# A change to a kernel

A Trainium2 kernel in raw Bass. Each change is traced through the code before it is run; then its result is given, and at the end why.

## The inputs

From the reference program:

~~~python
kernel_name = 'mk_adaln_ffn_d2_seqx_r4_cb9d26'
~~~

The reference program's inputs, by name, type and shape:

~~~text
x: float32 [4, 512, 256]
cond_8: float32 [4, 8]
L0_cond_weight: float32 [8, 256, 256]
L0_cond_mask: float32 [256, 256]
L0_cond_bias: float32 [256]
L0_ffn_router_w: float32 [8, 256]
L0_ffn_expert_weights: float32 [8, 256, 256]
L1_cond_W_base: float32 [256, 256]
L1_cond_b_base: float32 [256]
L1_cond_As: float32 [8, 16, 256]
L1_cond_Bs: float32 [8, 256, 16]
L1_ffn_gate_w: float32 [256, 8]
L1_ffn_exp_gate: float32 [8, 256, 352]
L1_ffn_exp_up: float32 [8, 256, 352]
L1_ffn_exp_down: float32 [8, 352, 256]
L1_ffn_sh_gate: float32 [2, 256, 352]
L1_ffn_sh_up: float32 [2, 256, 352]
L1_ffn_sh_down: float32 [2, 352, 256]
~~~

## The kernel

This version passes the check below. Parts that the changes do not touch are left out, as marked.

~~~python
from contextlib import ExitStack
import concourse.bass as bass
from concourse import mybir
ALU = mybir.AluOpType
ACT = mybir.ActivationFunctionType
AX = mybir.AxisListType
F32 = mybir.dt.float32
F16 = mybir.dt.float16
I32 = mybir.dt.int32
P = 128
HI, LO = 0, 1
PASSES = ((HI, HI), (LO, HI), (HI, LO))
SWB = 64.0
SH0 = SWB
SX = 8.0
SW = 64.0
# ... lines 17 to 22 left out
def build_program(nc, small, xT, x, wc, mask, w0, wbase, lora_a, lora_b, w1, out):
    B, _, KT, S = xT.shape
    D = KT * P
    N = B * S
    GH = wc.shape[0]
    TQ = wc.shape[3]
    Q = P // TQ
    E = 2 * w0.shape[0]
    NT = N // P
    TPB = S // P
    PAIRS = E // 2
    PW = 2 * D
    NP, _, PIECE = w1.shape
    FT = 3
    NEXP = E + 2
    FLAT = NP * PIECE
    WE = FLAT // NEXP
    F = (WE - FT * D) // (2 * KT)
    FS = [min(P, F - P * f) for f in range(FT)]
    SHARED = NEXP - E
    SHARES = 8
    K_TOP = 2
    HALF = P // 2
    TILES = ((N * K_TOP + E * (HALF - 1)) // HALF + 1) // 2
    FULL = (N * K_TOP // HALF - E) // 2
    OWNERS = FULL + 2 * (TILES - FULL)
    PAD = E
    MIXED = TILES - FULL
    CYCLE = TILES // (MIXED + 1)
# ... lines 52 to 54 left out
    REST = SF % P
    ST = SF // P + 1
# ... lines 57 to 65 left out
    ROW = 2 * D
    DUMMY = 3 * P
    ENTRIES = K_TOP * NT
    token_store = nc.dram_tensor("token_store", (N, ROW), F16).ap()
    results = nc.dram_tensor("results", (DUMMY + K_TOP * N, D), F32).ap()
    with ExitStack() as ctx:
# ... lines 72 to 95 left out
        ident16 = sb("ident16", [P, P], F16)
        before = sb("before", [P, P], F16)
        ones16 = sb("ones16", [P, P], F16)
        lane16 = sb("lane16", [P, P], F16)
        tile16 = sb("tile16", [P, TILES], F16)
        order16 = sb("order16", [P, ENTRIES], F16)
        lane = sb("lane", [P, 1], F32)
        dummy = sb("spare", [P, TILES], F32)
        slot_hi = sb("slot_hi", [P, ENTRIES], F32)
        slot_lo = sb("slot_lo", [P, ENTRIES], F32)
        inv = sb("inv", [P, 2, TILES], F32)
        row_f = sb("row_f", [P, TILES], F32)
        aux_f = sb("aux_f", [P, TILES], F32)
        row_in = sb("row_in", [P, TILES], I32)
        row_out = sb("row_out", [P, TILES], I32)
        rank_e = sb("rank_e", [P, E], F32)
        tile_no = sb("tile_no", [1, OWNERS, 2 * E], F32)
        t1 = sb("t1", [P, NT, E], F32)
        t2 = sb("t2", [P, NT, E], F32)
        lg = sb("lg", [P, NT, E], F32)
        ex = sb("ex", [P, NT, E], F32)
        oh1 = sb("oh1", [P, NT, E], F32)
        oh2 = sb("oh2", [P, NT, E], F32)
        coef = sb("coef", [P, NT, E], F32)
        sel16 = sb("sel16", [P, 2 * NT, E], F16)
        st = sb("st", [P, 9, NT], F32)
        M1, K1, M2, SUM, S2, REC, BIAS, W1, W2 = (st[:, i, :] for i in range(9))
# ... lines 123 to 154 left out
        rows = sb("rows", [P, 2, ROW], F16)
# ... lines 156 to 161 left out
        hot_lo = yg0[:].rearrange("p k t d -> p (k t d)").bitcast(F16).rearrange("p (n m) -> p n m", n=ENTRIES)
        hot_hi = wls[:].rearrange("p b a k d -> p (b a k d)")[:, 0:ENTRIES * 2 * TILES].rearrange(
            "p (n a i) -> p n a i", n=ENTRIES, a=2)
# ... lines 165 to 172 left out
        bank = [ctx.enter_context(nc.psum_tensor(f"bank{i}", [P, 512], F32)) for i in range(8)]
        bank16 = [b[:].bitcast(F16) for b in bank]
        names = (
# ... lines 176 to 204 left out
            "s_pclo",
# ... lines 206 to 212 left out
            "s_wlf",
            "s_wlhi",
            "s_wllo",
            "s_tr",
            "s_trhi",
            "s_trlo",
            "s_rt",
            "s_rows",
            "s_sel",
            "s_rank",
            "s_idx",
# ... lines 224 to 229 stand in the diff
            "s_gu",
            "s_sil",
            "s_prod",
            "s_ahi",
            "s_alo",
            "s_dn",
            "s_acc",
            "s_own_gu",
            "s_own_dn",
            "s_ra",
            "s_rx",
# ... lines 241 to 255 left out
        sm = {n: sem(n) for n in names}
# ... lines 257 to 260 left out
        s_piece = [sem(f"s_piece{c}") for c in range(NP)]
        s_row = [sem(f"s_row{c}") for c in range(2)]
        s_put = [sem(f"s_put{c}") for c in range(2)]
        s_yg = [[sem(f"s_yg{c}{k}") for k in range(K_TOP)] for c in range(B)]
        PARTS = [slice(0, TPB), slice(TPB, 2 * TPB), slice(2 * TPB, NT)]
        LORA = {1: 0, 2: 1, 4: 2, 6: 3}
        ALL = slice(0, NT)
# ... lines 268 to 283 left out
        def turned():
            return bank[6][:, 0:2 * D].rearrange("p (t k n) -> p t k n", t=2, k=KT)
        def known(i):
            return not isinstance(i, int) or 0 <= i < TILES
        def again(i):
            return not isinstance(i, int) or i >= 2
        def mixed(i):
            return i % CYCLE == 2 and i < MIXED * CYCLE
        def slot_tile(i):
            return FULL + i // CYCLE if mixed(i) else i - min((i + 1) // CYCLE, MIXED)
        def owner(i):
# ... lines 295 to 301 stand in the diff
            with eng.Fori(0, pairs) as j:
                step(j * 2 + 3, 1)
# ... lines 304 to 311 stand in the diff
            for k in range(KT):
                for h in range(GH):
                    sp.dma_start(wc_in[:, h, k], wc[h, k]).then_inc(s_wc[h * KT + k], 16)
            sp.dma_start(mask_in[:], mask).then_inc(sm["s_mask"], 16)
            def load_x(c):
                sp.dma_start(x_in[c], xT[c]).then_inc(s_xin[c], 16)
            def load_w0(j):
                sp.dma_start(w0_in[j], w0[j]).then_inc(s_w0in[j], 16)
            load_x(0)
            load_x(1)
            load_w0(0)
# ... lines 323 to 339 left out
            for i in range(NP):
                if i >= 2:
                    sp.wait_ge(sm["s_pclo"], i - 1)
# ... lines 343 to 349 left out
            sp.wait_ge(sm["s_pclo"], NP)
            for n in range(MIXED):
                at = nc.values_load_multi_w_load_instructions(
                    te[0:1, FULL + 2 * n + 1:FULL + 2 * n + 2], engines=(nc.sync.engine,), min_val=SHARED * WE,
                    max_val=(NEXP - 1) * WE,
                    skip_runtime_bounds_check_because="the table's entries are clamped where it is made")[1][0]
# ... lines 356 to 361 left out
            sp.wait_ge(s_put[0], 16 * ((TILES + 1) // 2))
            sp.wait_ge(s_put[1], 16 * (TILES // 2))
# ... lines 364 to 378 left out
        def _(pool):
            done = [0]
            def link(ins):
                done[0] += 1
                ins.then_inc(sm["s_pool"], 1)
                pool.wait_ge(sm["s_pool"], done[0])
# ... lines 385 to 387 left out
            nc.gpsimd.iota(lane16[:], [[1, P]], base=0, channel_multiplier=0, allow_small_or_imprecise_dtypes=True)
            nc.gpsimd.iota(tile16[:], [[1, TILES]], base=0, channel_multiplier=0,
                           allow_small_or_imprecise_dtypes=True)
            nc.gpsimd.iota(order16[:], [[1, ENTRIES]], base=DUMMY // P, channel_multiplier=0,
# ... lines 392 to 405 left out
            nc.gpsimd.affine_select(out=ident16[:], in_=ones16[:], compare_op=ALU.is_equal, fill=0.0, base=0,
# ... lines 407 to 409 left out
            for j in range(PAIRS):
                pool.wait_ge(sm["s_w0sc"], j + 1)
                for k in range(KT):
                    for n in range(PW // P):
                        at = slice(j * PW + n * P, j * PW + (n + 1) * P)
                        ins = nc.gpsimd.tensor_tensor(w0s[:, LO, k, at], w0_in[j][:, k, n * P:(n + 1) * P],
                                                      w0s[:, HI, k, at], ALU.subtract)
                ins.then_inc(sm["s_w0lo"], 1)
            for i in range(NP):
                pool.wait_ge(sm["s_pcsc"], i + 1)
                for n in range(SHARES):
                    part = slice(n * PIECE // SHARES, (n + 1) * PIECE // SHARES)
# ... lines 422 to 427 stand in the diff
                if i >= 2:
                    pool.wait_ge(sm["s_ra"], i - 1)
                pool.indirect_dma_start(rows[:, i % 2], None, token_store,
                                        bass.IndirectOffsetOnAxis(row_in[:, slot_tile(i):slot_tile(i) + 1], 0)
                                        ).then_inc(s_row[i % 2], 16)
            def put(i):
                pool.wait_ge(sm["s_ry"], i + 1)
                pool.indirect_dma_start(results,
                                        bass.IndirectOffsetOnAxis(row_out[:, slot_tile(i):slot_tile(i) + 1], 0),
                                        yb[:, i % 2], None).then_inc(s_put[i % 2], 16)
            for s in range(-4, TILES + 1):
                if known(s + 4):
                    fetch(s + 4)
                if known(s - 1):
                    put(s - 1)
        @block.scalar
        def _(act):
# ... lines 445 to 451 left out
            def w0_hi(j):
                act.wait_ge(s_w0in[j], 16)
                nc.scalar.activation(w0s[:, HI, :, j * PW:(j + 1) * PW], w0_in[j], ACT.Copy,
                                     scale=SW).then_inc(sm["s_w0hi"], 1)
            def w0_scaled(j):
                act.wait_ge(sm["s_w0hi"], j + 1)
                nc.scalar.activation(w0_in[j], w0_in[j], ACT.Copy, scale=SW).then_inc(sm["s_w0sc"], 1)
            act.wait_ge(sm["s_pool"], 2)
            nc.scalar.activation(exp_warm[:], ident[0:1, 0:1], ACT.Exp)
            act.wait_ge(sm["s_small"], 16)
            nc.scalar.activation(rs[:, :, :, HI], rin, ACT.Copy, scale=SW).then_inc(sm["s_rsp"], 1)
            def exps(n, tiles, scale):
                act.wait_ge(sm["s_exq"], n + 1)
                nc.scalar.activation(ex[:, tiles], ex[:, tiles], ACT.Exp, scale=scale).then_inc(sm["s_exp"], 1)
            h_hi(0, 0)
            w0_hi(0)
# ... lines 468 to 475 stand in the diff
            h_hi(0, 3)
            w0_hi(3)
            w0_scaled(3)
            act.wait_ge(s_x1[0], 16)
            def add_bias(t):
                nc.scalar.activation(x1[:, t], x1[:, t], ACT.Identity, bias=BIAS[:, t:t + 1]).then_inc(sm["s_bias"], 1)
            def tr_hi(m):
                act.wait_ge(sm["s_tr"], m + 1)
                nc.scalar.activation(xs[:, 2 * m:2 * m + 2, HI], turned(), ACT.Copy, scale=SX).then_inc(sm["s_trhi"], 1)
            def copy_rows(c, tiles=(0, TPB - 1)):
                for t in range(c * TPB + tiles[0], c * TPB + tiles[1] + 1):
                    act.wait_ge(sm["s_rt"], t + 1)
                    nc.scalar.activation(xrow[:, t], bank16[4 + t % 2][:, 0:2 * D],
                                         ACT.Copy).then_inc(sm["s_rows"], 1)
            def split_piece(i):
                act.wait_ge(s_piece[i], 16)
                nc.scalar.activation(w1s[:, HI, i * PIECE:(i + 1) * PIECE], piece[:, i % 2], ACT.Copy,
                                     scale=SW).then_inc(sm["s_pchi"], 1)
                act.wait_ge(sm["s_pchi"], i + 1)
                nc.scalar.activation(piece[:, i % 2], piece[:, i % 2], ACT.Copy, scale=SW).then_inc(sm["s_pcsc"], 1)
# ... lines 496 to 501 left out
            nc.scalar.activation(las[:, HI], la[:], ACT.Copy, scale=SW).then_inc(sm["s_lahi"], 1)
# ... lines 503 to 509 left out
            for m in range(TWO):
                if m in (1, 3):
                    exps((m + 1) // 2, PARTS[(m + 1) // 2], 1.0 / (SH0 * SW))
# ... lines 513 to 547 left out
            def shared_act(i):
# ... lines 549 to 556 left out
                nc.scalar.activation(sil[0:M, p], gate, ACT.Silu, scale=1.0 / (SH1 * SW)).then_inc(sm["s_sil"], 1)
                if i == EARLY + 1:
                    step(TILES, TILES % 2)
# ... lines 560 to 571 left out
            for i in range(EARLY):
                shared_act(i)
                if i == ST + 1:
                    exps(3, ALL, 1.0 / (SH1 * SW))
            def step(s, par):
                i, q = s + 1, 1 - par
                if known(i):
                    act.wait_ge(sm["s_rg"], i + 1)
                    if again(i):
                        act.wait_ge(sm["s_rprod"], i - 1)
                    nc.scalar.activation(sil[:, q, 0:F], bank[2 * q][:, 0:F], ACT.Silu,
                                         scale=1.0 / (SH1 * SW)).then_inc(sm["s_rsil"], 1)
                    act.wait_ge(sm["s_rprod"], i + 1)
                    if again(i):
# ... lines 586 to 588 left out
                if known(i):
                    act.wait_ge(sm["s_rd"], i + 1)
                    if again(i):
                        act.wait_ge(s_put[q], landed(i - 2, q))
                    nc.scalar.activation(yb[:, q], bank[6 + q][:, 0:D], ACT.Copy).then_inc(sm["s_ry"], 1)
            act.wait_ge(sm["s_prod"], EARLY)
            run_tiles(act, step, 1)
            act.wait_ge(sm["s_rprod"], TILES)
# ... lines 597 to 603 left out
        def _(dve):
            done = [0]
            def link(ins):
                done[0] += 1
                ins.then_inc(sm["s_dve"], 1)
                dve.wait_ge(sm["s_dve"], done[0])
            def h_lo(layer, c):
                for o in range(KT):
                    i = layer * B * KT + c * KT + o
                    dve.wait_ge(sm["s_hhi"], i + 1)
                    nc.vector.scalar_tensor_tensor(hs[:, LO, o, c * S:(c + 1) * S], h_bank(i)[:],
                                                   b_sc[:, layer, o:o + 1], hs[:, HI, o, c * S:(c + 1) * S],
                                                   ALU.add, ALU.subtract).then_inc(sm["s_hlo"], 1)
# ... lines 617 to 622 left out
            link(nc.vector.tensor_reduce(stack[:], ident[:].rearrange("p (q m) -> p m q", m=Q), AX.X, ALU.add))
# ... lines 624 to 627 left out
            nc.vector.tensor_scalar(b_sc[:, 0], b_in[:, 0], SH0, None, ALU.mult)
# ... lines 629 to 632 left out
            nc.vector.scalar_tensor_tensor(parts[:, :, LO], rin.rearrange("p l k e -> p (l k) e"), SW,
# ... lines 634 to 638 left out
            def each(a, tiles):
                return a[:, tiles].unsqueeze(2).to_broadcast([P, tiles.stop - tiles.start, E])
            def per_expert(a):
                return a.unsqueeze(1).to_broadcast([P, NT, E])
            def top(src, best, onehot, tiles):
                h = tiles.stop - tiles.start
                link(nc.vector.tensor_reduce(best[:, tiles], src, AX.X, ALU.max))
                link(nc.vector.tensor_tensor(t1[:, tiles], src, each(best, tiles), ALU.is_equal))
                link(nc.vector.tensor_tensor(t1[:, tiles], t1[:, tiles],
                                             rank_e[:].unsqueeze(1).to_broadcast([P, h, E]), ALU.mult))
                link(nc.vector.tensor_reduce(K1[:, tiles], t1[:, tiles], AX.X, ALU.max))
                link(nc.vector.tensor_tensor(onehot[:, tiles], t1[:, tiles], each(K1, tiles), ALU.is_equal))
            def largest(tiles):
                top(lg[:, tiles], M1, oh1, tiles)
                nc.vector.tensor_tensor(ex[:, tiles], lg[:, tiles], each(M1, tiles),
                                        ALU.subtract).then_inc(sm["s_exq"], 1)
            def second(tiles):
                link(nc.vector.scalar_tensor_tensor(t2[:, tiles], oh1[:, tiles], -FAR, lg[:, tiles], ALU.mult, ALU.add))
                top(t2[:, tiles], M2, oh2, tiles)
# ... lines 658 to 671 stand in the diff
                nc.vector.scalar_tensor_tensor(BIAS[:, tiles], S2[:, tiles], SH0 * SW, SUM[:, tiles], ALU.mult,
                                               ALU.mult).then_inc(sm["s_r0"], 1)
            def take_logits(layer, part, tiles):
                dve.wait_ge(sm["s_log"], 5 if layer else part + 1)
                at = bank[6 + layer][:, 2 * tiles.start * E:2 * tiles.stop * E].rearrange("p (t a e) -> p t e a", a=2, e=E)
                nc.vector.tensor_reduce(lg[:, tiles], at, AX.X, ALU.add).then_inc(sm["s_lg"], 1)
                dve.wait_ge(sm["s_lg"], 3 * layer + part + 1)
            dve.wait_ge(sm["s_const"], 1)
            take_logits(0, 0, PARTS[0])
            h_lo(0, 1)
            largest(PARTS[0])
            second(PARTS[0])
            shares0(0, PARTS[0])
# ... lines 685 to 695 left out
            def wl_sum(b):
# ... lines 697 to 699 left out
                nc.vector.scalar_tensor_tensor(wl[:, b % 2], lora_bank(b)[:], 1.0 / SW, wb_in[:], ALU.mult,
                                               ALU.add).then_inc(sm["s_wlf"], 1)
# ... lines 702 to 705 left out
            for m in range(TWO):
# ... lines 707 to 710 left out
                for j in range(PAIRS):
                    n = 2 * (m * PAIRS + j)
                    for h in range(2):
                        e = 2 * j + h
                        for a in range(2):
                            t = 2 * m + a
                            if h == 0:
                                dve.wait_ge(sm["s_ffn"], n + a + 1)
                            if e:
                                dve.wait_ge(sm["s_comb"], 2 * n + 2 * h + a - 1)
                            nc.vector.scalar_tensor_tensor(x1[:, t], bank[(n + a) % 4][:, h * D:(h + 1) * D],
                                                           coef[:, t, e:e + 1], x1[:, t], ALU.mult,
# ... lines 723 to 728 stand in the diff
                                                       ALU.subtract).then_inc(sm["s_lalo"], 1)
                        lora_scaled(0)
# ... lines 731 to 736 stand in the diff
                        wl_sum(LORA[m])
                    if j == 2 and m >= 1:
                        tr_lo(m - 1)
                if m in LORA:
                    wl_lo(LORA[m])
                if m in (3, 5):
                    lora_scaled((m + 1) // 2)
                if m == 0:
                    take_logits(0, 1, PARTS[1])
                    take_logits(0, 2, PARTS[2])
# ... lines 747 to 766 stand in the diff
                dve.wait_ge(sm["s_rank"], 1)
                link(nc.vector.tensor_scalar(cnt[:], bank[6][:, NT * E:NT * E + E], float(HALF - 1), None, ALU.add))
                nc.vector.tensor_scalar(whole[:], cnt[:], 7, None, ALU.arith_shift_right)
                link(nc.vector.tensor_scalar(cnt[:], cnt[:], 6, None, ALU.arith_shift_right))
                nc.vector.tensor_scalar(scan[:, 0, PAD:PAD + E], whole[:], 2.0, None, ALU.mult)
                link(nc.vector.scalar_tensor_tensor(scan[:, 0, PAD + E:], whole[:], -2.0, cnt[:], ALU.mult, ALU.add))
                for a, b, d in ((0, 1, 1), (1, 2, 2), (2, 1, 4), (1, 2, 8)):
                    link(nc.vector.tensor_tensor(scan[:, b, PAD:], scan[:, a, PAD:], scan[:, a, PAD - d:PAD - d + 2 * E],
                                                 ALU.add))
            def jumps(step):
                rank = bank[6][:, 0:NT * E].rearrange("p (t e) -> p t e", t=NT)
                if step == 0:
                    nc.vector.tensor_scalar(room[:], whole[:], float(P), None, ALU.mult)
# ... lines 780 to 782 left out
                    link(nc.vector.scalar_tensor_tensor(jump[:], jump[:], float(HALF), room[:], ALU.mult,
                                                        ALU.subtract))
                if step == 1:
                    nc.vector.scalar_tensor_tensor(t2[:], per_expert(base[:, 0]), float(HALF), rank, ALU.mult, ALU.add)
                    link(nc.vector.tensor_tensor(t1[:], rank, per_expert(room[:]), ALU.is_ge))
                    link(nc.vector.tensor_tensor(t1[:], t1[:], per_expert(jump[:]), ALU.mult))
                    nc.vector.tensor_tensor(t2[:], t2[:], t1[:], ALU.add).then_inc(sm["s_ranked"], 1)
                    dve.wait_ge(sm["s_ranked"], 1)
            def slots(step):
                if step == 0:
                    link(nc.vector.tensor_tensor(t1[:], oh1[:], t2[:], ALU.mult))
                    link(nc.vector.tensor_reduce(W1, t1[:], AX.X, ALU.add))
                if step == 1:
                    link(nc.vector.tensor_tensor(t1[:], oh2[:], t2[:], ALU.mult))
                    link(nc.vector.tensor_reduce(W2, t1[:], AX.X, ALU.add))
# ... lines 798 to 805 stand in the diff
                    nc.vector.tensor_scalar(hot_lo[:, n], lane16[:], slot_lo[:, n:n + 1], None, ALU.is_equal)
            def hot_tiles(step, part=0):
                n = slice(part * NT, (part + 1) * NT)
                shape = [P, NT, TILES]
                if step == 0:
                    nc.vector.tensor_tensor(hot_hi[:, n, 1], tile16[:].unsqueeze(1).to_broadcast(shape),
                                            slot_hi[:, n].unsqueeze(2).to_broadcast(shape),
                                            ALU.is_equal).then_inc(sm["s_even"], 1)
                if step == 1:
                    dve.wait_ge(sm["s_even"], 2)
                    nc.vector.tensor_scalar(hot_hi[:, :, 0], hot_hi[:, :, 1], lane[:, 0:1], None,
                                            ALU.mult).then_inc(sm["s_even"], 1)
                if step == 2:
                    dve.wait_ge(sm["s_even"], 3)
                    nc.vector.tensor_tensor(hot_hi[:, n, 1], hot_hi[:, n, 1],
                                            order16[:, n].unsqueeze(2).to_broadcast(shape),
                                            ALU.mult).then_inc(sm["s_hot"], 1)
            def slot_tokens():
                dve.wait_ge(sm["s_inv"], 1)
                nc.vector.tensor_copy(inv[:].rearrange("p a i -> p (a i)"), bank[7][:, 0:2 * TILES]
                                      ).then_inc(sm["s_taken"], 1)
                dve.wait_ge(sm["s_taken"], 1)
                link(nc.vector.scalar_tensor_tensor(row_f[:], inv[:, 1], float(P), inv[:, 0], ALU.mult, ALU.add))
                link(nc.vector.scalar_tensor_tensor(aux_f[:], inv[:, 1], 0.0, dummy[:], ALU.is_equal, ALU.mult))
                link(nc.vector.tensor_tensor(row_out[:], row_f[:], aux_f[:], ALU.add))
                link(nc.vector.tensor_scalar(aux_f[:], inv[:, 1], DUMMY // P + NT - 0.5, -float(N), ALU.is_gt, ALU.mult))
                link(nc.vector.scalar_tensor_tensor(row_f[:], row_f[:], -float(DUMMY), aux_f[:], ALU.add, ALU.add))
                nc.vector.tensor_scalar(row_in[:], row_f[:], 0.0, None, ALU.max).then_inc(sm["s_rowid"], 1)
            def tile_experts(step):
                if step == 0:
# ... lines 836 to 839 left out
                if step == 1:
                    link(nc.vector.tensor_reduce(tef[:], tile_no[:], AX.X, ALU.add))
                    return
                link(nc.vector.tensor_scalar(odd[:], tef[:], E - 0.5, -float(E * WE), ALU.is_gt, ALU.mult))
                link(nc.vector.tensor_scalar(tef[:], tef[:], float(2 * E - 1), float(WE), ALU.min, ALU.mult))
                link(nc.vector.tensor_tensor(tef[:], tef[:], odd[:], ALU.add))
                link(nc.vector.tensor_scalar(te[:], tef[:], float(SHARED * WE), None, ALU.add))
# ... lines 847 to 854 left out
            def combine(n, part=range(TPB)):
# ... lines 856 to 860 left out
                if n in DIRECT:
                    dve.wait_ge(sm["s_w1"], 1)
                    dve.wait_ge(s_yg[c][k], 16)
                    for q in part:
                        t = c * TPB + q
                        ins = nc.vector.scalar_tensor_tensor(x1[:, t], yg[c][:, k, q], (W1, W2)[k][:, t:t + 1],
                                                             x1[:, t], ALU.mult, ALU.add)
                else:
                    dve.wait_ge(sm["s_scaled"], SCALED.index(n) * TPB + part[-1] + 1)
                    tiles = slice(c * TPB + part[0], c * TPB + part[-1] + 1)
                    ins = nc.vector.tensor_tensor(x1[:, tiles], x1[:, tiles], yg[c][:, k, part[0]:part[-1] + 1], ALU.add)
                if part[-1] == TPB - 1:
                    ins.then_inc(sm["s_cmb"], 1)
            def shared_dve(i, between=None):
# ... lines 875 to 881 left out
                nc.vector.scalar_tensor_tensor(prod[0:M, p], up, SA / (SH1 * SW), sil[0:M, p], ALU.mult,
# ... lines 883 to 885 left out
                if between is not None:
                    between()
                dve.wait_ge(sm["s_ahi"], i + 1)
                low = acts[:, c % 2, f, LO] if f < ST - 1 else acts[REST:2 * REST, c % 2, f, HI]
                nc.vector.tensor_tensor(low, prod[0:M, p], acts[0:M, c % 2, f, HI],
                                        ALU.subtract).then_inc(sm["s_alo"], 1)
            def first_rows():
                for i in range(2):
                    dve.wait_ge(sm["s_ra"], i + 1)
                    nc.vector.tensor_copy(rT[:, i].rearrange("p a k n -> p (a k n)").bitcast(F32),
                                          bank[2 * i][:, 0:D]).then_inc(sm["s_rx"], 1)
            def accumulate(c):
                if c == B - 1:
# ... lines 899 to 913 stand in the diff
                        combine(0, range(TPB // 2, TPB))
            tr_lo(TWO - 1)
# ... lines 916 to 922 stand in the diff
            for i in range(EARLY):
                shared_dve(i, between.get(i))
                if i == 2:
                    largest(ALL)
                if i == 5:
                    jumps(0)
                    jumps(1)
                if i == 6:
                    slots(1)
                if i == 13:
                    slot_tokens()
                if i in DOWN:
                    accumulate(DOWN[i])
            def step(s, par):
                i, q = s - 1, 1 - par
                if known(i):
                    dve.wait_ge(sm["s_rc"], i + 1)
                    if again(i):
# ... lines 941 to 947 left out
                if known(i) and again(i):
                    dve.wait_ge(sm["s_ra"], i + 1)
                    dve.wait_ge(sm["s_ru"], i - 1)
                    nc.vector.tensor_copy(rT[:, par].rearrange("p a k n -> p (a k n)").bitcast(F32),
                                          bank[4][:, 0:D]).then_inc(sm["s_rx"], 1)
                i = s + 1
                if known(i):
                    dve.wait_ge(sm["s_ru"], i + 1)
                    dve.wait_ge(sm["s_rsil"], i + 1)
                    nc.vector.scalar_tensor_tensor(prod[:, q, 0:F], bank[2 * q + 1][:, 0:F], SA / (SH1 * SW),
                                                   sil[:, q, 0:F], ALU.mult, ALU.mult).then_inc(sm["s_rprod"], 1)
                    dve.wait_ge(sm["s_rhi"], i + 1)
# ... lines 960 to 966 stand in the diff
                shared_dve(i, (lambda: combine(n, range(TPB // 2))) if i > 3 * ST else None)
                if i > 3 * ST:
                    combine(n, range(TPB // 2, TPB))
                if i in DOWN:
                    accumulate(DOWN[i])
                if i == 3 * ST:
                    combine(1)
            for n in range(FIRST_SUM + B * ST - 3 * ST - 1, B * K_TOP):
                combine(n)
            accumulate(B - 1)
        @block.tensor
        def _(pe):
            def group(out_ap, terms, s=None):
                for i, (l, r) in enumerate(terms):
                    mm = nc.tensor.matmul(out_ap, l, r, start=(i == 0), stop=(i == len(terms) - 1))
                if s is not None:
                    mm.then_inc(sm[s], 1)
                return mm
            def pair(outs, upper, lower, s):
                for i in range(len(upper)):
                    for out_ap, terms in zip(outs, (upper, lower)):
                        l, r = terms[i]
                        mm = nc.tensor.matmul(out_ap, l, r, start=(i == 0), stop=(i == len(terms) - 1))
                mm.then_inc(sm[s], 1)
# ... lines 991 to 996 left out
            for k in range(KT):
                for h in range(GH):
                    pe.wait_ge(s_wc[h * KT + k], 16)
                    for b in range(B):
                        for q in range(TQ):
                            mm = nc.tensor.matmul(bank[b][q * Q:(q + 1) * Q, k * D:(k + 1) * D], mix[:, h * B + b],
                                                  wc_in[:, h, k, q], start=(h == 0), stop=(h == GH - 1))
                        if h == GH - 1 and k == KT - 1:
                            mm.then_inc(sm["s_mixed"], 1)
# ... lines 1006 to 1019 left out
            def logits(layer, c):
                pe.wait_ge(sm["s_hlo"], (layer * B + c + 1) * KT)
                for t in range(c * TPB, (c + 1) * TPB):
                    mm = group(bank[6 + layer][:, 2 * t * E:2 * (t + 1) * E],
                               [(hs[:, a, k, t * P:(t + 1) * P], rs[:, layer, k].rearrange("p a e -> p (a e)"))
                                for k in range(KT) for a in (HI, LO)])
                if c % 2 == 1 or (layer == 0 and c == 0):
                    mm.then_inc(sm["s_log"], 1)
# ... lines 1028 to 1035 left out
            def lora(b):
# ... lines 1037 to 1043 left out
                for k in range(KT):
                    mm = group(lora_bank(b)[:, k * D:(k + 1) * D],
                               [(las[:, x, k * P:(k + 1) * P], lbw[:, b % 2, y]) for x, y in PASSES])
                mm.then_inc(sm["s_lora"], 1)
            def transposes(m):
# ... lines 1049 to 1054 left out
                for a in range(2):
                    for k in range(KT):
                        o = (a * KT + k) * P
                        mm = nc.tensor.transpose(bank[6][:, o:o + P], x1[:, 2 * m + a, k * P:(k + 1) * P], ident[:])
                mm.then_inc(sm["s_tr"], 1)
            def token_rows(c, tiles):
                for t in range(c * TPB + tiles[0], c * TPB + tiles[1] + 1):
                    if t >= c * TPB + 2:
                        pe.wait_ge(sm["s_rows"], t - 1)
                    for a in range(2):
                        for k in range(KT):
                            o = (a * KT + k) * P
                            mm = nc.tensor.transpose(bank16[4 + t % 2][:, o:o + P], hs[:, a, k, t * P:(t + 1) * P],
                                                     ident16[:])
                    mm.then_inc(sm["s_rt"], 1)
# ... lines 1070 to 1105 left out
            def first_rows(i):
                pe.wait_ge(s_row[i % 2], landed(i, i % 2))
                pe.wait_ge(sm["s_prod"], EARLY - 1 + i)
                for a in range(2):
                    for k in range(KT):
                        o = (a * KT + k) * P
                        mm = nc.tensor.transpose(bank16[2 * i][:, o:o + P], rows[:, i % 2, o:o + P], ident16[:])
                mm.then_inc(sm["s_ra"], 1)
            def down(c, parts=(range(ST),)):
                for part in parts:
                    pe.wait_ge(sm["s_alo"], c * ST + part[-1] + 1)
                    for q in range(TPB):
# ... lines 1118 to 1129 left out
                        for f in part:
                            for n, (a, b) in enumerate(DOWN_PASSES[f]):
                                mm = nc.tensor.matmul(bank[4 + q][:, 0:D],
                                                      acts[:, c % 2, f, a, q * P:(q + 1) * P], w_dn(b, f),
                                                      start=(f == 0 and n == 0), stop=(f == ST - 1 and n == 1))
                        if part[-1] == ST - 1:
                            mm.then_inc(sm["s_dn"], 1)
            def gate_up(i, between=None):
                c, f, p = i // ST, i % ST, side(i)
                if i == 0:
                    pe.wait_ge(sm["s_pclo"], -(-SHARED * WE // PIECE))
# ... lines 1141 to 1144 left out
                for g in range(2 if f < ST - 1 else 1):
                    if g and between is not None:
                        transposes(between)
                    mm = group(bank[2 * p + g][0:P if f < ST - 1 else 2 * REST],
                               [(w_gu(a, k, g, f), hs[:, b, k, c * S:(c + 1) * S])
                                for k in range(KT) for a, b in PASSES])
                mm.then_inc(sm["s_gu"], 1)
            def ranks():
                pe.wait_ge(sm["s_sel"], 1)
                sel = sel16[:].rearrange("p t e -> p (t e)")
                nc.tensor.matmul(bank[6][:, 0:NT * E], before[:], sel[:, NT * E:], start=True, stop=False)
                for d in range(1, NT):
                    nc.tensor.matmul(bank[6][:, 0:NT * E], ones16[:], sel[:, (NT - d) * E:(2 * NT - d) * E],
                                     start=False, stop=(d == NT - 1))
                for t in range(NT, 2 * NT):
                    mm = nc.tensor.matmul(bank[6][:, NT * E:NT * E + E], ones16[:], sel[:, t * E:(t + 1) * E],
                                          start=(t == NT), stop=(t == 2 * NT - 1))
# ... lines 1162 to 1167 stand in the diff
                                          hot_hi[:, n].rearrange("p a i -> p (a i)"),
                                          start=(n == 0), stop=(n == ENTRIES - 1))
                mm.then_inc(sm["s_inv"], 1)
            def experts(ap):
                return nc.values_load_multi_w_load_instructions(
                    ap, engines=(nc.tensor.engine,), min_val=SHARED * WE, max_val=(NEXP - 1) * WE,
                    skip_runtime_bounds_check_because="the table's entries are clamped where it is made")[1]
            for i in range(EARLY):
                gate_up(i, TWO - 1 if i == 0 else None)
                if i == 1:
                    layer1_input(B - 1)
                if i == 2:
                    logits(1, B - 1)
                if i == 3:
                    token_rows(B - 1, (0, 1))
                if i == 4:
                    token_rows(B - 1, (2, 3))
                if i == 5:
                    ranks()
                if i == 13:
# ... lines 1188 to 1203 stand in the diff
                    if again(i):
                        pe.wait_ge(sm["s_ry"], i - 1)
                    if down_own is None:
                        group(bank[6 + q][:, 0:D],
                              [(aT[0:FS[f], q, f, a], w1s[0:FS[f], b, bass.ds(down_at + (KT * 2 * F + f * D), D)])
                               for f in range(FT) for a, b in PASSES], "s_rd")
                    else:
                        pe.wait_ge(sm["s_own_dn"], down_own)
                        pair((bank[6 + q][0:HALF, 0:D], bank[6 + q][HALF:P, 0:D]),
                             [(aT[0:FS[f], q, f, a, 0:HALF],
                               w1s[0:FS[f], b, bass.ds(down_at + (KT * 2 * F + f * D), D)])
                              for f in range(FT) for a, b in PASSES],
# ... lines 1216 to 1218 left out
                if known(i):
                    pe.wait_ge(sm["s_rlo"], i + 1)
                    for f in range(FT):
                        for a in range(2):
                            o = (2 * f + a) * P
                            mm = nc.tensor.transpose(bank16[5][0:FS[f], o:o + P],
                                                     ract[:, par, a, f * P:f * P + FS[f]], ident16[:])
                    mm.then_inc(sm["s_rc"], 1)
                i = s + 2
                if known(i):
                    pe.wait_ge(sm["s_rx"], i + 1)
                    if gate_own is not None:
                        pe.wait_ge(sm["s_own_gu"], gate_own)
                    for g, done in enumerate(("s_rg", "s_ru")):
                        if gate_own is None:
                            group(bank[2 * par + g][:, 0:F],
                                  [(rT[:, par, a, k], w1s[:, b, bass.ds(gate_at + (k * 2 + g) * F, F)])
                                   for k in range(KT) for a, b in PASSES], done)
                        else:
                            pair((bank[2 * par + g][0:HALF, 0:F], bank[2 * par + g][HALF:P, 0:F]),
                                 [(rT[:, par, a, k, 0:HALF], w1s[:, b, bass.ds(gate_at + (k * 2 + g) * F, F)])
                                  for k in range(KT) for a, b in PASSES],
                                 [(rT[:, par, a, k, HALF:P], own_gu[:, b, (k * 2 + g) * F:(k * 2 + g + 1) * F])
# ... lines 1242 to 1245 left out
            for s in range(-2, 3):
                step(s, s % 2, places[owner(s - 1)] if s >= 1 else None, places[-1 if mixed(s + 2) else owner(s + 2)],
                     gate_own=16 if mixed(s + 2) else None)
            with pe.Fori(0, TURNS) as j:
                d0, g1, d1, d3 = experts(te8[0:1, bass.ds(j, 1), 0].rearrange("p a b -> p (a b)"))
                step(j * CYCLE + 3, 1, d0, d3, down_own=j * 16 + 16)
                step(j * CYCLE + 4, 0, d1, g1, gate_own=j * 16 + 32)
                d2, d3, g2, g3 = experts(te8[0:1, bass.ds(j, 1), 1].rearrange("p a b -> p (a b)"))
                step(j * CYCLE + 5, 1, d2, g2)
                step(j * CYCLE + 6, 0, d3, g3)
            last = owner(TILES - CYCLE - 1)
            low = experts(te[0:1, OWNERS - 2:OWNERS - 1])
            places = experts(te[0:1, last + 1:FULL])
            for s in range(3 + CYCLE * TURNS, TILES + 1):
                if s == TILES - CYCLE:
                    places = experts(te[0:1, last:last + 1]) + places
                step(s, s % 2, low[0] if mixed(s - 1) else places[owner(s - 1) - last],
                     places[owner(s + 2) - last - (s < TILES - CYCLE)] if known(s + 2) else None,
                     down_own=16 * MIXED if mixed(s - 1) else None)
                if s == TILES - 2:
                    gate_up(EARLY)
                if s == TILES - 1:
                    pe.wait_ge(sm["s_rprod"], TILES)
                    gate_up(EARLY + 1)
            pe.wait_ge(sm["s_rcx"], TILES)
            for i in range(EARLY, B * ST):
                if i > EARLY + 1:
                    gate_up(i)
                if i in DOWN:
                    pe.wait_ge(sm["s_ry"], TILES)
                    down(DOWN[i])
            down(B - 1, (range(ST - 2), range(ST - 2, ST)))
def kernel(x, cond_8, L0_cond_weight, L0_cond_mask, L0_cond_bias, L0_ffn_router_w, L0_ffn_expert_weights,
# ... lines 1279 to 1284 left out
    N, KT = Bb * S, D // P
    E, R, _ = L1_cond_As.shape
# ... lines 1287 to 1312 left out
    ins = {
# ... lines 1314 to 1331 left out
    aps = {n: nc.dram_tensor(n, a.shape, mybir.dt.from_np(a.dtype), kind="ExternalInput").ap()
           for n, a in ins.items()}
    out = nc.dram_tensor("out", (P, N // P, D), F32, kind="ExternalOutput").ap()
    build_program(nc, out=out, **aps)
    r = run_bass_kernel_spmd(nc, [ins], core_ids=[0])
    return r.results[0]["out"].reshape(P, N // P, D).transpose(1, 0, 2).reshape(Bb, S, D)
~~~

## The check

Each version is built for the chip and then run in the instruction-level simulator with its race detector on. The run must end, and the outputs must be finite and agree with the reference within bounds. A version can fail by a data race, a semaphore race, a deadlock, NaN or inf, wrong values, a read of memory that it has not written, or a refusal by the build. The simulator fills memory that was never written with NaN and refuses most reads of bytes that still belong to an earlier tile.

## Change 1, to the kernel above

~~~diff
--- before.py
+++ after.py
@@ -224,6 +224,8 @@
             "s_ranked",
             "s_even",
             "s_hot",
+            "s_slots",
+            "s_lanes",
             "s_inv",
             "s_taken",
             "s_rowid",
@@ -295,7 +297,7 @@
             return FULL + 2 * (i // CYCLE) if mixed(i) else slot_tile(i)
         def landed(i, par):
             return i * 8 + (16 - 8 * par)
-        def run_tiles(eng, step, ahead, beside=None):
+        def run_tiles(eng, step, ahead):
             for s in range(-2, 3):
                 step(s, s % 2)
             pairs = (TILES - 3 - ahead) // 2
@@ -304,8 +306,6 @@
                 step(j * 2 + 4, 0)
             for s in range(3 + 2 * pairs, TILES):
                 step(s, s % 2)
-                if beside is not None:
-                    beside(s)
         @block.sync
         def _(sp):
             sp.dma_start(tiny[:], small).then_inc(sm["s_small"], 16)
@@ -422,6 +422,11 @@
                     at = slice(i * PIECE + part.start, i * PIECE + part.stop)
                     ins = nc.gpsimd.tensor_tensor(w1s[:, LO, at], piece[:, i % 2, part], w1s[:, HI, at], ALU.subtract)
                 ins.then_inc(sm["s_pclo"], 1)
+            pool.wait_ge(sm["s_pclo"], NP)
+            pool.wait_ge(sm["s_slots"], 1)
+            for n in range(5 * ENTRIES // 8, ENTRIES):
+                ins = nc.gpsimd.tensor_scalar(hot_lo[:, n], lane16[:], slot_lo[:, n:n + 1], None, ALU.is_equal)
+            ins.then_inc(sm["s_lanes"], 1)
             pool.wait_ge(sm["s_tok"], 16 * B)
             pool.wait_ge(sm["s_rowid"], 1)
             def fetch(i):
@@ -468,8 +473,8 @@
             h_hi(0, 1)
             w0_scaled(0)
             w0_hi(1)
+            w0_scaled(1)
             exps(0, PARTS[0], 1.0 / (SH0 * SW))
-            w0_scaled(1)
             h_hi(0, 2)
             w0_hi(2)
             w0_scaled(2)
@@ -658,14 +663,15 @@
                 link(nc.vector.tensor_tensor(t1[:, tiles], oh1[:, tiles], oh2[:, tiles], ALU.add))
             def shares0(part, tiles):
                 dve.wait_ge(sm["s_exp"], part + 1)
+                nc.vector.tensor_reduce(SUM[:, tiles], ex[:, tiles], AX.X, ALU.add)
                 link(nc.vector.tensor_tensor(t1[:, tiles], ex[:, tiles], t1[:, tiles], ALU.mult))
                 link(nc.vector.tensor_reduce(S2[:, tiles], t1[:, tiles], AX.X, ALU.add))
-                link(nc.vector.tensor_reduce(SUM[:, tiles], ex[:, tiles], AX.X, ALU.add))
                 link(nc.vector.scalar_tensor_tensor(S2[:, tiles], SUM[:, tiles], EPS_TOPK, S2[:, tiles], ALU.mult,
                                                     ALU.add))
                 link(nc.vector.reciprocal(REC[:, tiles], S2[:, tiles]))
-                link(nc.vector.tensor_scalar(REC[:, tiles], REC[:, tiles], 1.0 / (SH0 * SW), None, ALU.mult))
-                link(nc.vector.tensor_tensor(coef[:, tiles], t1[:, tiles], each(REC, tiles), ALU.mult))
+                link(nc.vector.scalar_tensor_tensor(coef[:, tiles], t1[:, tiles], 1.0 / (SH0 * SW), each(REC, tiles),
+                                                    ALU.mult, ALU.mult))
+            def bias0(tiles):
                 link(nc.vector.tensor_tensor(t1[:, tiles], t1[:, tiles], coef[:, tiles], ALU.mult))
                 link(nc.vector.tensor_reduce(S2[:, tiles], t1[:, tiles], AX.X, ALU.add))
                 link(nc.vector.reciprocal(SUM[:, tiles], SUM[:, tiles]))
@@ -723,6 +729,8 @@
                                                            ALU.add).then_inc(sm["s_comb"], 1)
                     if m == 0 and j == 0:
                         h_lo(0, 3)
+                    if m == 0 and j == 1:
+                        bias0(PARTS[0])
                     if m == 0 and j == 2:
                         dve.wait_ge(sm["s_lahi"], 1)
                         nc.vector.scalar_tensor_tensor(las[:, LO], la[:], SW, las[:, HI], ALU.mult,
@@ -731,6 +739,7 @@
                         lora_scaled(1)
                     if m in (1, 3) and j == 2 - m // 2:
                         shares0((m + 1) // 2, PARTS[(m + 1) // 2])
+                        bias0(PARTS[(m + 1) // 2])
                     if j == 0 and m >= 3 and m % 2 == 1:
                         h_lo(1, (m - 3) // 2)
                     if j == 1 and m in LORA:
@@ -747,20 +756,20 @@
                 if m in (0, 2):
                     largest(PARTS[m // 2 + 1])
                     second(PARTS[m // 2 + 1])
-            def shares1(s):
-                if s == TILES - 5:
+            def shares1(q):
+                if q == 0:
                     dve.wait_ge(sm["s_exp"], 4)
                     link(nc.vector.tensor_tensor(t1[:], oh1[:], oh2[:], ALU.add))
                     link(nc.vector.tensor_tensor(t1[:], ex[:], t1[:], ALU.mult))
                     link(nc.vector.tensor_reduce(S2, t1[:], AX.X, ALU.add))
-                if s == TILES - 4:
+                if q == 1:
                     link(nc.vector.reciprocal(REC, S2))
                     link(nc.vector.tensor_scalar(REC, REC, 1.0 / (SA * SW), None, ALU.mult))
                     link(nc.vector.tensor_tensor(coef[:], t1[:], each(REC, ALL), ALU.mult))
-                if s == TILES - 3:
+                if q == 2:
                     link(nc.vector.tensor_tensor(t1[:], oh1[:], coef[:], ALU.mult))
                     link(nc.vector.tensor_reduce(W1, t1[:], AX.X, ALU.add))
-                if s == TILES - 2:
+                if q == 3:
                     link(nc.vector.tensor_tensor(t1[:], oh2[:], coef[:], ALU.mult))
                     nc.vector.tensor_reduce(W2, t1[:], AX.X, ALU.add).then_inc(sm["s_w1"], 1)
             def groups():
@@ -798,8 +807,10 @@
                     link(nc.vector.tensor_copy(idx[:], st[:, 7:9]))
                     link(nc.vector.tensor_scalar(idx[:], idx[:], 7, None, ALU.arith_shift_right))
                     link(nc.vector.tensor_copy(slot_hi[:], idx[:].rearrange("p k t -> p (k t)")))
-                    link(nc.vector.scalar_tensor_tensor(slot_lo[:], slot_hi[:], -float(P),
-                                                        st[:, 7:9].rearrange("p k t -> p (k t)"), ALU.mult, ALU.add))
+                    nc.vector.scalar_tensor_tensor(slot_lo[:], slot_hi[:], -float(P),
+                                                   st[:, 7:9].rearrange("p k t -> p (k t)"), ALU.mult,
+                                                   ALU.add).then_inc(sm["s_slots"], 1)
+                    dve.wait_ge(sm["s_slots"], 1)
             def hot_lanes(k):
                 dve.wait_ge(sm["s_pclo"], NP)
                 for n in range(k * ENTRIES // 8, (k + 1) * ENTRIES // 8):
@@ -899,15 +910,18 @@
                     dve.wait_ge(sm["s_cmb"], B * K_TOP)
                 for q in range(TPB):
                     t = c * TPB + q
-                    if c == 0:
+                    if c == 0 and q < 2:
                         hot_lanes(2 * q)
-                        if q < TPB - 1:
-                            hot_lanes(2 * q + 1)
+                        hot_lanes(2 * q + 1)
+                    if c == 0 and q == 2:
+                        hot_lanes(2 * q)
                     if c == 1 and q == TPB - 2:
                         first_rows()
                     dve.wait_ge(sm["s_dn"], t + 1)
                     nc.vector.scalar_tensor_tensor(x1[:, t], bank[4 + q][:, 0:D], 1.0 / (SA * SW), x1[:, t],
                                                    ALU.mult, ALU.add).then_inc(sm["s_acc"], 1)
+                    if c == 1:
+                        shares1(q)
                     if c == 2 and q == 1:
                         combine(0, range(TPB // 2))
                     if c == 2 and q == 2:
@@ -916,7 +930,7 @@
             def chosen():
                 second(ALL)
                 nc.vector.tensor_copy(sel16[:, NT:], t1[:]).then_inc(sm["s_sel"], 1)
-            between = {2: lambda: take_logits(1, 0, ALL), 3: chosen, 5: groups, 6: lambda: slots(0), 7: lambda: hot_tiles(0, 0), 8: lambda: hot_lanes(7),
+            between = {2: lambda: take_logits(1, 0, ALL), 3: chosen, 5: groups, 6: lambda: slots(0), 7: lambda: hot_tiles(0, 0),
                        9: lambda: hot_tiles(0, 1), 10: lambda: hot_tiles(1), 11: lambda: hot_tiles(2, 0),
                        12: lambda: hot_tiles(2, 1), 13: lambda: tile_experts(0), 14: lambda: tile_experts(1),
                        15: lambda: tile_experts(2)}
@@ -960,7 +974,7 @@
                     nc.vector.tensor_tensor(ract[:, q, LO], prod[:, q, 0:F], ract[:, q, HI],
                                             ALU.subtract).then_inc(sm["s_rlo"], 1)
             dve.wait_ge(sm["s_ahi"], EARLY)
-            run_tiles(dve, step, 4, shares1)
+            run_tiles(dve, step, 1)
             step(TILES, TILES % 2)
             for i in range(EARLY, B * ST):
                 n = FIRST_SUM + i - 3 * ST - 1
@@ -1162,6 +1176,7 @@
                 mm.then_inc(sm["s_rank"], 1)
             def inverse():
                 pe.wait_ge(sm["s_hot"], 2)
+                pe.wait_ge(sm["s_lanes"], 1)
                 pe.wait_ge(sm["s_acc"], TPB)
                 for n in range(ENTRIES):
                     mm = nc.tensor.matmul(bank[7][:, 0:2 * TILES], hot_lo[:, n],
@@ -1188,16 +1203,20 @@
                     inverse()
                 if i in DOWN:
                     down(DOWN[i])
+            def turn_rows(i, par):
+                pe.wait_ge(s_row[par], landed(i, par))
+                for a in range(2):
+                    for k in range(KT):
+                        o = (a * KT + k) * P
+                        mm = nc.tensor.transpose(bank16[4][:, o:o + P], rows[:, par, o:o + P], ident16[:])
+                mm.then_inc(sm["s_ra"], 1)
             def step(s, par, down_at, gate_at, down_own=None, gate_own=None):
                 q = 1 - par
                 i = s + 2
-                if known(i) and again(i):
-                    pe.wait_ge(s_row[par], landed(i, par))
-                    for a in range(2):
-                        for k in range(KT):
-                            o = (a * KT + k) * P
-                            mm = nc.tensor.transpose(bank16[4][:, o:o + P], rows[:, par, o:o + P], ident16[:])
-                    mm.then_inc(sm["s_ra"], 1)
+                if known(i) and again(i) and not (isinstance(s, int) and s == 0):
+                    turn_rows(i, par)
+                if isinstance(s, int) and s == -1:
+                    turn_rows(2, 0)
                 i = s - 1
                 if known(i):
                     pe.wait_ge(sm["s_rcx"], i + 1)
~~~

### Trace

1. Hunks, in order.
- New semaphores `s_slots`, `s_lanes`.
- `run_tiles` loses `beside`.
- Pool: builds `hot_lo[:, n]` for n from `5*ENTRIES//8`, after `s_pclo`, `s_slots`; raises `s_lanes`.
- ACT: `w0_scaled(1)` moves ahead of `exps(0, ...)`.
- `shares0`: the `SUM` reduce moves up, unlinked; two ops fuse; the tail becomes `bias0` (`t1`, `coef`, `S2`, `SUM`, `BIAS`, `s_r0`).
- `bias0(PARTS[0])` at m=0, j=1; the other parts directly after `shares0`.
- `shares1` is indexed by q.
- The `slot_lo` write raises `s_slots`.
- `accumulate`: `hot_lanes` 0 to 4 only; `shares1(q)` at c=1 (`t1`, `coef`, `W1`, `W2`).
- `between` loses `hot_lanes(7)`.
- DVE `run_tiles(dve, step, 1)`.
- `inverse` waits on `s_lanes`.
- PE: `turn_rows`; tile 2 is turned at s=-1 instead of s=0 (`bank[4]`, `rows[:, 0]`, `s_row[0]`, `s_ra`).

2. Sizes. `PARTS`, `h_lo(0, 3)` and `token_rows(B - 1, (2, 3))` give B=4, TPB=4, NT=16, ENTRIES=32. The scan over `2 * E` in four doublings gives E=8. Then TILES = ((4096+504)//64+1)//2 = 36, FULL = 28, MIXED = 8, CYCLE = 4.

3. Coverage of `hot_lo`. DVE: q=0 gives k=0,1, q=1 gives k=2,3, q=2 gives k=4, so n=0..19. Pool: n=20..31. All 32 entries are written once. PE reads the Pool part behind `s_lanes` and the DVE part behind `pe.wait_ge(sm["s_acc"], TPB)`, whose increments follow those writes on DVE. Pool reads `slot_lo` behind `s_slots`, and its own `lane16` behind `pool.wait_ge(sm["s_pclo"], NP)`, the same wait that guards DVE's `hot_lanes`. All operands are in SBUF, legal for GpSimd. No cycle forms: `s_slots` comes at i=6, `s_rowid` at i=13 after `inverse`.

4. `shares0`. The unlinked `SUM` reduce is followed by two linked ops before `SUM` is read. The Trainium skill, "VectorE: DVE Perf Modes", says one intervening DVE op or a semaphore removes the stale read; both stand here. The fused op computes t1·const·REC, the same product up to rounding; the constant 1/4096 is a power of two.

5. Delayed `bias0(PARTS[0])`. Between `shares0(0, ...)` and m=0, j=1 the printed code runs the combine ops and `h_lo(0, 3)`, which touch neither `t1[:, 0:4]`, `S2` nor `SUM`. `largest(PARTS[1])` comes after the j loop and writes tiles 4..7. The order of `s_r0` increments stays 0, 1, 2. Its waiter is left out. On ACT, `w0_scaled(1)` waits only on ACT's own `s_w0hi`.

6. `shares1` at c=1. It overwrites `W1`, `W2` (rows 7, 8 of `st`) and `t1`. Their last use as slots is `slots(1)` at i=6, with `dve.wait_ge(sm["s_slots"], 1)` after the read. `first_rows()` at c=1, q=2 needs `s_ra`, hence `s_rowid` from i=13, so `accumulate(1)` runs later than i=13. `s_exp` reaches 4 at ACT i=ST+1, earlier. Pool reads only `slot_lo`. The q=3 write to `t1` follows the linked `W1` reduce. `run_tiles(dve, step, 1)`: pairs = 32//2 = 16, loop s=3..34, tail s=35, with s+1 ≤ 35 a known tile; the DVE step indices printed are s-1, s+1 and one assigned in left-out lines. The loop counts fit.

7. The moved transposes. `turn_rows(2, 0)` at s=-1 waits `s_row[0] >= landed(2, 0)` = 32. `fetch(2)` needs `s_ra >= 1` and comes at Pool s=-2, before any `put`. No deadlock. `s_ra` keeps its order: 1, 2 from `first_rows`, 3 from tile 2. It writes `bank16[4][:, 0:512]`, that is fp32 columns 0..255 of `bank[4]`.

8. Who reads `bank[4]` before that write? `accumulate(c)` reads `bank[4 + q][:, 0:D]`, so q=0 reads `bank[4]`. The last such read before the tile phase is c=1, q=0, t=4. `turn_rows` holds no wait on DVE. PE step -2 precedes it and holds `pe.wait_ge(sm["s_rx"], 1)` for i=0. `s_rx` first rises in DVE `first_rows()` at c=1, q=2, after the q=0 and q=1 accumulates on the same queue. So if `accumulate(1)` is the last early one, as the place of `first_rows` indicates, that read is ordered before the write.

9. The read of tile 2 and the next write. DVE copies `bank[4][:, 0:D]` for tile 2 at its step 0, behind `s_ra >= 3` and `s_ru >= 1`, and raises `s_rx` to 3. In the version before the change, tile i is turned at s=i-2 and the gate of the same step waits `s_rx >= i+1`, so tile i+1's transposes follow the copy of tile i. After the change: s=-1 turns tile 2, its gate waits `s_rx >= 2` (i=1). s=0 turns nothing, its gate for i=2 waits `s_rx >= 3`. s=1 turns tile 3 after that wait. The copy of tile 2 is complete before tile 3 is written.

10. Does anything else write `bank[4]` between s=-1 and the DVE copy? PE step -1 continues with the down block (i=-2, unknown), the `bank16[5]` block (i=s, unknown) and the gate into `bank[2]`, `bank[3]`. Step 0 writes `bank16[5]` behind `s_rlo >= 1` and the gate into banks 0, 1. None touches bank 4. `bank[5]` was read by accumulate q=1, before `s_rx` 1.

11. Does the earlier `s_ra` = 3 release something too soon? Pool `fetch(4)` waits `s_ra >= 3` and overwrites `rows[:, 0]`; the increment sits on the last transpose of tile 2, and the Trainium skill, "TensorE: Matmul & The Clock Gate", states matmuls end in program order. Is `s_row[0]` ambiguous? Increments: fetch 0 gives 16, fetch 2 gives 32 after `s_ra >= 1`, fetch 4 gives 48 after `s_ra >= 3`, which itself follows PE's wait for 32. One DMA is in flight per value. The DVE copy into `rT[:, 0]` still waits `s_ru >= 1`, the end of tile 0's gate reads.

12. Pool against DVE on `hot_lo`. It aliases `yg0`; Pool writes n=20..31 from i=6 on, DVE wrote those bytes earlier only from i=8 or `accumulate(0)`, behind the same `s_pclo` wait. What else lives in `yg0` earlier is in left-out lines. Later gathers into `yg0` follow the puts, which follow `inverse`. DVE reads `lane16` and `slot_lo` concurrently, reads only, and writes disjoint rows.

13. Weighing. Most moved accesses met a closing wait in the printed lines. The riskiest new access is the `bank[4]` write by `turn_rows(2, 0)` at s=-1, closed by `pe.wait_ge(sm["s_rx"], i + 1)` in step -2; next are the unlinked `SUM` reduce, closed by the following `link`, and the Pool writes to `hot_lo`, closed by `s_pclo` and `s_lanes`. The remaining risk is a race through aliases in left-out lines or a refusal of the Pool `is_equal` with a pointer scalar. The version is expected to pass.

Verdict before the run: it passes the check (chance of passing: 70 in 100).

### Result

The version deadlocked.

~~~text
DeadlockException: Deadlock detected!
simulate(): machine quiescent with 5 timeline(s) still parked — deadlock:
  The program has branches, so an instruction said to be still to come may never run.
  Core 0: DVE is stuck at I-2147 (EventSemaphore, just before kernel.py:965): s_ra (Sem165) is 36 and must be >= 37. Everything found on this core that adds to it has run; PE I-4922 (Matmult, kernel.py:1211) is the last in program order.
  Core 0: PL is stuck at I-773 (RegisterMove, just before kernel.py:440): s_ry (Sem176) is 33 and must be >= 34. ACT I-1132 (Activation, kernel.py:598) adds 1 on each pass of its loop, and ACT is stuck in that loop at I-1141; 3 more instructions would add to it.
  Core 0: ACT is stuck at I-1141 (EventSemaphore, just before kernel.py:592): s_rprod (Sem170) is 35 and must be >= 36. DVE I-2135 (TensorScalarPtr, kernel.py:971) adds 1 on each pass of its loop, and DVE is stuck in that loop at I-2147; 1 more instruction would add to it.
  Core 0: SP is stuck at I-251 (EventSemaphore, just before kernel.py:367): s_put0 (Sem213) is 272 and must be >= 288. PL I-778 (DMACopy, kernel.py:440) would add 16, but comes 3 instructions after I-773, where PL is stuck.
  Core 0: PE is stuck at I-5104 (EventSemaphore, just before kernel.py:995): s_rcx (Sem174) is 34 and must be >= 35. DVE I-2123 (TensorCopy, kernel.py:959) adds 1 on each pass of its loop, and DVE is stuck in that loop at I-2147; 3 more instructions would add to it.
~~~

## Trying a fix

DVE waits at `s_ra` for 37, while only TILES = 36 tiles are turned and PE's last transpose has run. With `run_tiles(dve, step, 1)`, `pairs` is (36 - 3 - 1)//2 = 16, so the loop runs s = 3 to 34. The block that waits `s_ra` for i + 1 copies tile s + 2 (its assignment is left out, but 34 + 2 + 1 = 37 fits). In a loop `known(i)` is always true, so tile 36 is awaited. DVE then never makes the last `s_rprod`, which parks ACT, and through it Pool and SP; PE lacks `s_rcx` 35. The change from 4 to 1 set this off. A repair must keep s + 2 at most 35 in the loop: 2 does so. ACT's printed look-ahead is s + 1, so its 1 stays.

~~~diff
--- before.py
+++ after.py
@@ -975,5 +975,5 @@
                                             ALU.subtract).then_inc(sm["s_rlo"], 1)
             dve.wait_ge(sm["s_ahi"], EARLY)
-            run_tiles(dve, step, 1)
+            run_tiles(dve, step, 2)
             step(TILES, TILES % 2)
             for i in range(EARLY, B * ST):
~~~

With 2, `pairs` is 31//2 = 15, the loop covers s = 3 to 32 and looks no further than tile 34. Steps 33, 34 and 35 are unrolled, where `known` cuts off tile 36 but keeps tile 35; `step(TILES, ...)` still follows. Parities hold, since the tail starts at an odd s. The remaining risk is a fault after the tile loop, which the deadlock hid, such as the combines with the earlier `W1` and `W2`; their waits look complete. Chance of passing: 91 in 100.

The patched version passed the check.

The run confirms that the deadlock is gone and that no fault after the tile loop was hidden behind it; the patched version was not run on a chip. The patch cures the fault: the copy for the tile 36 that does not exist goes, together with its wait, and the waits of the 36 real tiles stay. It gives up one of the 16 loop trips, so steps 33 and 34 are unrolled, and keeps the rest of the change. The value 3 would do equally, as (36 - 3 - 3)//2 is also 15.

## Why change 1 failed

The rule comes from the code: the last loop step plus the step's furthest look-ahead must stay below TILES, because `known` cannot filter an index that is not an integer. The old value 4 ended the loop at s = 30, tile 32. The wait is unsatisfiable, so a chip would hang too (not run); the Trainium skill, "Debugging Trainium Hangs", lists such waits as a cause.

The trace in hindsight. Step 6 went wrong: "loop s=3..34, tail s=35, with s+1 ≤ 35 a known tile; the DVE step indices printed are s-1, s+1 and one assigned in left-out lines. The loop counts fit." It tested only s+1 and assumed the third index harmless. The printed code pins that index: PE's step sets `i = s + 2` and reads `rT[:, par, a, k]` after `s_rx`, and DVE writes `rT[:, par]` after `s_ra`. Step 9 itself used the offset, placing the copy of tile 2 at DVE step 0, but never carried it to s = 34. No step noted that `known` passes every loop index. "The loop counts fit" is false, and so is the expected pass of step 13. The sizes of step 2 hold: 288 = 16 × 18 in the message matches TILES = 36.

To carry over. When a change alters the trip count of a hardware loop whose bounds guard is true for every non-integer index, run the last trip with the step's largest look-ahead and compare each wait value with the total number of increments the producer makes.
